# A change to a kernel

A Trainium2 kernel in raw Bass. Each change is traced through the code before it is run; then its result is given, and at the end why.

## The inputs

From the reference program:

~~~python
kernel_name = 'mk_recurrent_d1_jaxref_r8_8e566e'
~~~

The reference program's inputs, by name, type and shape:

~~~text
L0_attn_inputs: float32 [8, 512, 128]
L0_attn_W_qkv: float32 [128, 4096]
L0_attn_W_out: float32 [2048, 128]
L0_ffn_gate_w: float32 [128, 8]
L0_ffn_gate_b: float32 [8]
L0_ffn_w1: float32 [8, 128, 512]
L0_ffn_b1: float32 [8, 512]
L0_ffn_w2: float32 [8, 512, 128]
L0_ffn_b2: float32 [8, 128]
~~~

## The kernel

This version passes the check below. Parts that the changes do not touch are left out, as marked.

~~~python
from contextlib import ExitStack
import numpy as np
import concourse.bass as bass
from concourse import mybir
F32 = mybir.dt.float32
F16 = mybir.dt.float16
U32 = mybir.dt.uint32
BF16 = mybir.dt.bfloat16
ALU = mybir.AluOpType
ACT = mybir.ActivationFunctionType
AX_X = mybir.AxisListType.X
P = 128
NB, SEQ, D = 8, 512, 128
TOK = NB * SEQ
NT = TOK // P
QT = SEQ // P
E, FF = 8, 512
FC = FF // P
HQ, HKV, DH = 32, 16, 64
WS = 64.0
EPS = 1e-5
BIG = 1e30
GROUPS = [[(0, 0, 0)], [(0, 1, 0), (0, 3, 384)], [(0, 2, 0), (1, 2, 256)], [(1, 0, 0)],
# ... lines 24 to 26 left out
NG = len(GROUPS)
SLOTS = 2
GB = SLOTS * NG
BODIES = NB * HKV // SLOTS
HALF = BODIES // 2
BLK = 256
BT = BLK // P
NBLK = (2 * TOK + E * (BLK - 1)) // BLK
LOAD, STEP, PARTS = 2, 4, 2
WORD = 8
# ... lines 37 to 40 left out
UNROLL = 2
# ... lines 42 to 115 left out
def build(nc, x, w_qkv, w_out, gate_w, gate_b, w1, b1, w2, b2, out):
    slopes = [float(s) for s in alibi_slopes()]
    ctx = ExitStack()
    with ctx:
# ... lines 120 to 123 left out
        X = sb("X", [P, NT, D], F32)
# ... lines 125 to 142 left out
        wo_hi = sb("wo_hi", [P, HKV, D], F16)
        wo_lo = sb("wo_lo", [P, HKV, D], F16)
        mix = sb("mix", [P, NT, D], F32)
        att = sb("att", [P, NT, D], F32)
        b2_row = sb("b2_row", [P, E, D], F16)
# ... lines 148 to 159 left out
        top = sb("top", [P, 8, NT], F32)
        tri32 = sb("tri32", [P, P], F32)
        tri = sb("tri", [P, P], F16)
        chosen = sb("chosen", [P, NT + 1, E], F16)
        ecmp = sb("ecmp", [P, E, E], F32)
        per_e = sb("per_e", [P, 4, E], F32)
        slot_f = sb("slot_f", [P, 2, NT], F32)
        slot_of = sb("slot_of", [P, 2, NT], U32)
        slot_bits = sb("slot_bits", [P, 2, 2, NT], U32)
        blk_f = sb("blk_f", [P, NBLK], F32)
        eights = sb("eights", [1, NBLK // WORD, WORD], F32)
        word_f = sb("word_f", [1, NBLK // WORD], F32)
        blk_word = sb("blk_word", [1, NBLK // WORD], U32)
# ... lines 173 to 185 left out
        scratch, block_no, steps = (route[:, 6 * NT * E + a:6 * NT * E + b].rearrange("p (x y) -> p x y", y=y) for a, b, y in (
# ... lines 187 to 189 left out
        wo_in = wx_hi32[:, E * FC * D - E * D - HKV * D:E * FC * D - E * D]
# ... lines 191 to 194 left out
        SHIFT = ((0, 32), (64, 96))
# ... lines 196 to 198 left out
        V_HI, V_LO = 2, 4 + SLOTS * DH
# ... lines 200 to 214 left out
        y_sb = piece(8).rearrange("p (k t d) -> p k t d", k=2, t=BT)
        slot_x = nc.dram_tensor("slot_x", (NBLK * BLK, 2 * D), F16).ap()
        slot_y = nc.dram_tensor("slot_y", (NBLK * BLK, D), F32).ap()
        outs = ctx.enter_context(nc.psum_tensor("outs", [P, 1024], F32))
# ... lines 219 to 225 stand in the diff
            gated0 gated1 gated2 rd0 rd1 nrm0 nrm1 op acc ta0 ta1 ah0 ah1 al0 al1 rows
            turnc crow0 crow1 copied
            qst0 qst1 kst0 kst1 scales
            qmm0 qmm1 qh0 qh1 ql0 ql1 kmm kh kl vmm vh vl
            fin0 fin1 fin2 outd""".split()
        s = {n: sem("s_" + n) for n in names}
        for step in ("scored", "exp", "lo", "valued"):
            for u in range(NG):
# ... lines 234 to 241 left out
        def need(eng, name, value):
            if not (isinstance(value, int) and value <= 0):
                eng.wait_ge(s[name], value)
        def group_done(eng, step, n, u):
            need(eng, f"{step}{u % NG}", n * SLOTS + u // NG + 1)
        def slot_scored(eng, n, sl):
            group_done(eng, "scored", n, sl * NG + NG - 1)
        bodies_of_half = [0, HALF]
        def one_window(engine_name, tasks, w, lo, hi, phase, late=(), part=None):
            table = ORDER[lo // HALF][engine_name]
            for name, off, at in table:
                n = w + off
                if name[0] not in tasks or name == "O0" and n in late or (isinstance(w, int) and not lo <= n < hi):
                    continue
                if isinstance(w, int) and n == lo and name in AHEAD[engine_name]:
                    continue
                if part is not None and at * part[1] // 100 != part[0]:
                    continue
# ... lines 260 to 269 stand in the diff
                tasks[name[0]](lo, lo % UNROLL, int(name[1:]))
        def enter_bodies(engine_name, tasks, lo, hi):
            bodies_of_half[:] = lo, hi
            for w in (lo - 2, lo - 1):
                one_window(engine_name, tasks, w, lo, hi, w)
        def run_bodies(eng, engine_name, tasks, lo, hi):
            start, end = lo + (max(TWICE) + UNROLL if lo == 0 else 2 * UNROLL), hi - UNROLL
            for w in range(lo, start):
                one_window(engine_name, tasks, w, lo, hi, w)
            with eng.Fori(start // UNROLL, end // UNROLL) as i_:
                for c in range(UNROLL):
                    one_window(engine_name, tasks, i_ * UNROLL + c, lo, hi, c)
            for w in range(end, hi):
                one_window(engine_name, tasks, w, lo, hi, w)
        def leave_bodies(engine_name, tasks, lo, hi, late=()):
# ... lines 285 to 288 left out
        def begin_half(engine_name, tasks, lo, hi, b):
# ... lines 290 to 292 left out
            for i, name in enumerate(names):
                if i == b:
                    tasks[name[0]](lo, lo % UNROLL, int(name[1:]))
            b -= len(AHEAD["PE"])
            each = (blocks - len(AHEAD["PE"])) // 2
            if b >= 0:
                one_window(engine_name, tasks, lo - 2 + b // each, lo, hi, lo + b // each, part=(b % each, each))
        def block_done(eng, step, j, c):
            need(eng, step, j * STEP + c + 1)
        def store_done(eng, j, c):
            need(eng, f"ystore{c % 2}", (j * (STEP // 2) + c // 2 + 1) * 16)
        def fill_part(j, c, g):
            return ((j - FILL_FROM) * STEP + c) * PARTS + g
        stage_of = [stage[:, i, :] for i in range(NSTG)]
        SPLITS = [
# ... lines 308 to 316 stand in the diff
        def wx_chunk(w, n):
            return w[:, bass.ds(n, 1), :, :].rearrange("p g a d -> p (g a d)")
        def split_hi(i):
            name, src, hi, _ = SPLITS[i]
            nc.scalar.wait_ge(s[name], 16)
            nc.scalar.activation(hi, src, ACT.Copy, scale=WS).then_inc(s["whi"], 1)
        def split_lo(i):
            _, src, hi, lo = SPLITS[i]
# ... lines 325 to 332 stand in the diff
            return a.unsqueeze(2).to_broadcast([P, NT, E])
        ev = eidx[:, :].unsqueeze(1).to_broadcast([P, NT, E])
        RANK = E * FC
        M_ps, S_ps, O_ps, G_ps = ps[0:2], ps[2:4], ps[4:6], ps[6:8]
        def bank_of(name):
            users_of = G_USERS[bodies_of_half[0] // HALF]
            return next(G_ps[b] for b, users in enumerate(users_of) if name in [user for user, _ in users])
        def bank_free(n, name):
            users = next(users for users in G_USERS[bodies_of_half[0] // HALF] if name in [user for user, _ in users])
            i = [user for user, _ in users].index(name)
            for back in range(1, len(users) + 1):
                user, off = users[i - back]
                body = n + off - users[i][1] - (1 if back > i else 0)
                if isinstance(body, int) and not bodies_of_half[0] <= body < bodies_of_half[1]:
                    continue
                last_reader = {"Q0": "ql0", "Q1": "ql1", "K0": "kl", "V0": "vl", "O0": "acc", "C0": f"crow{SLOTS - 1}"}[user]
                need(nc.tensor, last_reader, body + 1)
                return
        LAST = NT - QT
        PIECES = [(0, LAST // 2), (LAST // 2, LAST), (LAST, NT)]
        def out_chunk(v, c):
            t0, t1 = PIECES[c]
            return v[:, t0:t1, :].rearrange("p t d -> p (t d)")
        def finish(eng, c):
            need(eng, "silu", c + 1)
            eng.wait_ge(s["acc"], BODIES if c == 2 else BODIES - PAIRS)
            eng.wait_ge(s["xend"], 64)
            a, g, xx = (out_chunk(v, c) for v in (att, mix, X))
# ... lines 361 to 367 stand in the diff
            if n < FIRST_SENT:
                return []
            t = n - FIRST_SENT + len([b for b in TWICE if b <= n])
            more = [(t - 1, UNROLL, TWICE.index(n))] if n in TWICE else []
            return more + [(t, n % UNROLL, (n - FIRST_SENT) // UNROLL)]
# ... lines 373 to 377 left out
        def v_bank():
            return bank_of("V0")[:, :].rearrange("p (t c) -> p t c", t=QT)
# ... lines 380 to 395 left out
        def _(sp):
# ... lines 397 to 404 left out
            sp.dma_start(gw[:, 0:E], gate_w).then_inc(s["sm"], 16)
            sp.dma_start(gb[:, :], gate_b.rearrange("(a e) -> a e", a=1).to_broadcast([P, E])).then_inc(s["sm"], 16)
            sp.dma_start(b1_in[:, :], b1.rearrange("e (c p) -> (e c) p", p=P)).then_inc(s["sm"], 16)
            for r in (0, 32):
                sp.dma_start(b2_in[r:r + 1, :], b2.rearrange("(a e) d -> a (e d)", a=1)).then_inc(s["sm"], 16)
            sp.dma_start(wo_in.rearrange("p (j d) -> p j d", d=D),
                         w_out.rearrange("(j p) d -> p j d", p=P)).then_inc(s["wo"], 16)
# ... lines 412 to 414 left out
            def stack_queries(n, _, sl):
# ... lines 416 to 419 left out
                for h in range(2):
                    hi, lo = (q_raw[sl][DH * h:DH * h + DH, part, :] for part in range(2))
                    sp.dma_start(q_st[sl][h][0:DH, :, :], hi.unsqueeze(1).to_broadcast([DH, 2, SEQ]))\
                      .then_inc(s[f"qst{sl}"], 16)
                    sp.dma_start(q_st[sl][h][DH:2 * DH, 0, :], lo).then_inc(s[f"qst{sl}"], 16)
            def stack_keys(n, par, sl):
# ... lines 426 to 430 left out
                hi, to = raw[:, 0, :], k_st[par][sl]
                sp.dma_start(to[DH:2 * DH, 0, :], hi).then_inc(s[f"kst{sl}"], 16)
# ... lines 433 to 450 left out
            sp.wait_ge(s["attz"], 1)
# ... lines 452 to 472 left out
            for at in range(UNROLL):
                sp.wait_ge(s[f"sent{at}"], (HALF - FIRST_SENT) // UNROLL * 32)
            sp.wait_ge(s[f"sent{UNROLL}"], len(TWICE) * 32)
# ... lines 476 to 494 left out
            for c, (t0, t1) in enumerate(PIECES):
                sp.wait_ge(s[f"fin{c}"], 1)
                sp.dma_start(ot[:, t0:t1, :], X[:, t0:t1, :]).then_inc(s["outd"], 16)
            sp.wait_ge(s["outd"], 16 * len(PIECES))
        @block.gpsimd
        def _(pool):
# ... lines 501 to 507 left out
            pool.affine_select(out=kmask[:, :], in_=kmask[:, :], compare_op=ALU.is_ge, fill=-BIG,
                               base=SEQ - P, pattern=[[-1, SEQ]], channel_multiplier=1).then_inc(s["consts"], 1)
# ... lines 510 to 513 left out
            def row(ins):
                nonlocal rows
                rows += 1
                ins.then_inc(s["rows"], 1)
# ... lines 518 to 540 left out
            pool.iota(eidx[:, :], [[1, E]], base=0, channel_multiplier=0,
                      allow_small_or_imprecise_dtypes=True).then_inc(s["consts"], 1)
            pool.memset(b2_row[:, :, :], 0.0).then_inc(s["consts"], 1)
            pool.memset(ones[:, :], 1.0).then_inc(s["consts"], 1)
# ... lines 545 to 551 left out
            for i in range(WORD):
                pool.memset(eights[:, :, i:i + 1], float(E ** i))
            pool.memset(chosen[:, NT, :], 0.0).then_inc(s["consts"], 1)
            pool.iota(steps[:, :, :], [[0, E], [BLK, TOK // BLK]], base=0, channel_multiplier=0,
                      allow_small_or_imprecise_dtypes=True).then_inc(s["consts"], 1)
            pool.iota(ecmp[:, :, :], [[1, E], [-1, E]], base=0, channel_multiplier=0,
                      allow_small_or_imprecise_dtypes=True).then_inc(s["consts"], 1)
            pool.iota(block_no[:, :, :], [[1, NBLK], [0, E]], base=0, channel_multiplier=0,
                      allow_small_or_imprecise_dtypes=True).then_inc(s["consts"], 1)
            pool.memset(tri32[:, :], 1.0).then_inc(s["small"], 1)
            pool.wait_ge(s["small"], 3)
            pool.affine_select(out=tri32[:, :], in_=tri32[:, :], compare_op=ALU.is_ge, fill=0.0,
                               base=-1, pattern=[[1, P]], channel_multiplier=-1).then_inc(s["small"], 1)
# ... lines 565 to 585 stand in the diff
                for t, at, used in sent_with(n, par):
                    if isinstance(t, int) and (t, k) == (0, 0):
                        pool.wait_ge(s["routed"], 1)
                        pool.wait_ge(s["zeros"], 16 * ZERO_DMAS)
                    need(pool, f"sent{at}", used * 32)
                    if k == 0:
                        pool.wait_ge(s["rhi"], t + 1)
                        pool.tensor_tensor(row_now[at][:, D:2 * D], mix[:, bass.ds(t, 1), :].rearrange("p a d -> p (a d)"),
                                           row_now[at][:, 0:D], ALU.subtract).then_inc(s["ready0"], 1)
# ... lines 595 to 615 left out
            def lo_part(n, _, u):
                group_done(pool, "exp", n, u)
                r = u % NG
                pool.tensor_tensor(t_lo[r], t_p[r], upper(t_p[r]), ALU.subtract).then_inc(s[f"lo{u % NG}"], 1)
            def weights_lo(n, _par, _):
                pool.wait_ge(s["w_hi"], n + 1)
                pool.tensor_tensor(wx_chunk(wx_lo, n), wx_raw[:, :, :].rearrange("p a d -> p (a d)"),
                                   wx_chunk(wx_hi, n), ALU.subtract).then_inc(s["w_lo"], 1)
            def add_expert(n, par, _):
                t = n - HALF
                for k in range(2):
                    pool.wait_ge(s[f"weighed{k}"], t + 1)
                m = mix[:, bass.ds(t, 1), :].rearrange("p a d -> p (a d)")
# ... lines 629 to 635 stand in the diff
            fetches = {"L": lo_part, "I": fetch_ready, "D": fetch, "G": add_expert}
            enter_bodies("POOL", fetches, HALF, BODIES)
            run_bodies(pool, "POOL", fetches, HALF, BODIES)
            leave_bodies("POOL", fetches, HALF, BODIES)
            finish(pool, 0)
        @block.tensor
        def _(pe):
# ... lines 643 to 646 left out
            def turn_inputs(q):
                for t in range(q * QT, (q + 1) * QT):
                    if q == 0 or t % 2 == 0:
                        pe.wait_ge(s["xnD"], t + 1 if q == 0 else QT + (t - QT) // 2 + 1)
                    else:
                        pe.wait_ge(s["xnA"], (t - QT) // 2 + 1)
                    mm = pe.transpose(x_bank(q)[:, (t % QT) * P:(t % QT + 1) * P], mix[:, t, :], ident[:, :])
                mm.then_inc(s["xtr"], 1)
            def queries(n, _, sl):
                bank_free(n, f"Q{sl}")
                if isinstance(n, int) and n == 0:
                    pe.wait_ge(s["wlo"], Q_PART + 1)
# ... lines 659 to 662 left out
            def keys(n, _par, _):
                bank_free(n, "K0")
                if isinstance(n, int) and n == 0:
                    pe.wait_ge(s["wlo"], K_PART + 1)
                    pe.wait_ge(s["xlo"], 1)
# ... lines 668 to 671 left out
            def vals(n, _par, _):
                bank_free(n, "V0")
                if isinstance(n, int) and n == 0:
                    pe.wait_ge(s["wlo"], V_PART + 1)
# ... lines 676 to 678 left out
                for t in range(QT):
                    tok = slice(t * P, (t + 1) * P)
                    mm = three(bank_of("V0")[:, tok], x_hi[:, tok], x_lo[:, tok], wv_hi[:, w], wv_lo[:, w])
                mm.then_inc(s["vmm"], 1)
            def rough(n, par, j):
# ... lines 684 to 691 left out
                if isinstance(n, int) and n == 0 and j == 0:
                    pe.wait_ge(s["xlo"], NB)
                for i, c0 in ROUNDS[r]:
                    w = (i + 1) * P
                    for h in range(2):
                        head = slice(DH * h, DH * h + DH)
                        mm = pe.matmul(M_ps[h][:, c0:c0 + w], q_raw[sl][head, 0, i * P:(i + 1) * P],
                                       k_st[par][sl][head, 0, 0:w], start=True, stop=True)
                mm.then_inc(s[f"rough{sl}"], 1)
            def turn_shifts(n, par, _):
# ... lines 702 to 705 left out
                for i in range(QT):
                    mm = pe.matmul(bank_of("C0")[:, i * P:(i + 1) * P], spread[par][:, i, :], ident16[:, :],
                                   start=True, stop=True)
                mm.then_inc(s["turnc"], 1)
            def scores(n, par, u):
# ... lines 711 to 729 left out
                pe.matmul(d, late_k[late, :], late_q[late, LATE:P].unsqueeze(1).to_broadcast([P - LATE - 1, len(first), P - LATE]),
                          start=False, stop=True, skip_group_check=True).then_inc(s[f"scored{u % NG}"], 1)
            def values(n, par, u):
# ... lines 733 to 740 left out
                lo = slice(V_LO + sl * DH, V_LO + (sl + 1) * DH)
                for h, kt, c0 in GROUPS[r]:
# ... lines 743 to 745 left out
                    for i in range(kt, QT):
                        d = O_ps[h][:, i * (DH + 1):(i + 1) * (DH + 1)]
                        c = slice(c0 + (i - kt) * P, c0 + (i - kt + 1) * P)
# ... lines 749 to 751 left out
                        pe.matmul(d[:, OUT_COL[sl]:OUT_COL[sl] + DH], p_hi, v[:, lo], start=False, stop=False,
                                  skip_group_check=True)
                        mm = pe.matmul(d, t_lo[r][:, c], v[:, with_one], start=False,
                                       stop=(closes and i == QT - 1), skip_group_check=True)
# ... lines 756 to 761 stand in the diff
                    for t in range(QT):
                        tok = slice(t * P, (t + 1) * P)
                        mm = three(bank_of("O0")[:, tok], aT[par][sl][:, tok],
                                   aT[par][sl][:, (QT + t) * P:(QT + t + 1) * P],
                                   wo_hi[:, j, :].rearrange("p a d -> p (a d)"),
                                   wo_lo[:, j, :].rearrange("p a d -> p (a d)"),
                                   start=(sl == 0 and t == 0), stop=(sl == SLOTS - 1), shared_bank=True)
                mm.then_inc(s["op"], 1)
# ... lines 770 to 772 left out
            turn_inputs(0)
            bodies_of_half[:] = 0, HALF
            keys(0, 0, 0)
            queries(0, 0, 0)
            queries(0, 0, 1)
# ... lines 778 to 798 stand in the diff
                rank = ps[4][:, RANK:RANK + (NT + 1) * E]
                pe.matmul(rank, tri[:, :], chosen[:, :, :].rearrange("p t e -> p (t e)"), start=True, stop=False,
                          skip_group_check=True)
                for t in range(NT):
                    mm = pe.matmul(rank[:, (t + 1) * E:].rearrange("p (t e) -> p t e", e=E), ones[:, :],
# ... lines 804 to 811 stand in the diff
            pe.wait_ge(s["w_lo"], HALF)
            def hidden(j, c, e, g):
                if g == 0:
                    need(pe, f"xload{c // LOAD % 2}", (j + c // STEP + 1) * 16)
# ... lines 816 to 818 left out
                for i in range(FC // PARTS):
                    w = bass.ds(e * FC + g * (FC // PARTS) + i, 1)
                    mm = three(S_ps[g][:, i * BLK:(i + 1) * BLK].rearrange("p (k q) -> p k q", k=BT),
                               wx_hi[:, w, 0, :].rearrange("p a d -> p (a d)"),
                               wx_lo[:, w, 0, :].rearrange("p a d -> p (a d)"), x_hi, x_lo)
                mm.then_inc(s[f"hmm{g}"], 1)
            def down(j, c, e, g):
# ... lines 826 to 832 left out
                for f in range(g * (FC // PARTS), (g + 1) * (FC // PARTS)):
                    w = bass.ds(e * FC + f, 1)
                    for t in range(BT):
                        cols = slice(f * BLK + t * P, f * BLK + (t + 1) * P)
                        mm = three(y[:, t * D:(t + 1) * D], h_hi[:, c % 2, cols], h_lo[:, c % 2, cols],
# ... lines 838 to 840 left out
                if g == PARTS - 1:
                    mm.then_inc(s["ymm"], 1)
# ... lines 843 to 846 left out
            def number(b):
                if b % WORD == 0:
                    pe.reg_load(word[b // WORD % 2], blk_word[0:1, b // WORD:b // WORD + 1])
                pe.reg_alu(expert[b % 4], word[b // WORD % 2], 3 * (b % WORD), ALU.logical_shift_right)
                pe.reg_alu(expert[b % 4], expert[b % 4], E - 1, ALU.bitwise_and)
            def step_of(j, c, g):
                b = j * STEP + c
                if b + 1 < NBLK:
                    hidden(j, c + 1, expert_of(b + 1), g)
# ... lines 856 to 861 stand in the diff
                hidden(0, 0, expert_of(0), g)
            for sl in range(SLOTS):
                pe.wait_ge(s[f"al{sl}"], HALF)
# ... lines 865 to 886 left out
            for g in range(PARTS):
                pe.wait_ge(s[f"gelu{g}"], NBLK)
            pe.wait_ge(s["yout"], NBLK)
# ... lines 890 to 892 left out
        def _(act):
            def roots(k, t0, t1):
                act.wait_ge(s["var"], k + 1)
                act.activation(rs[:, 1, t0:t1], rs[:, 0, t0:t1], ACT.Sqrt).then_inc(s["rstd"], 1)
            def turned_hi(q):
                act.wait_ge(s["xtr"], q + 1)
                act.copy(xT_hi[:, q * SEQ:(q + 1) * SEQ], x_bank(q)).then_inc(s["xhi"], 1)
            def norm_odd(q):
                for t in range(q * QT + 1, (q + 1) * QT, 2):
                    act.activation(mix[:, t, :], X[:, t, :], ACT.Identity, bias=rs[:, 4, t:t + 1],
                                   scale=rs[:, 2, t:t + 1]).then_inc(s["xnA"], 1)
            def q_hi(n, _, sl):
# ... lines 905 to 907 left out
                act.activation(q_raw[sl][:, 0, :], bank_of(f"Q{sl}")[:, :], ACT.Copy,
                               scale=qscale[:, kv_head(n, sl)]).then_inc(s[f"qh{sl}"], 1)
# ... lines 910 to 915 left out
            def v_hi_part(n, par, _):
                act.wait_ge(s["vmm"], n + 1)
                group_done(act, "valued", n - 2, GB - 1)
                act.activation(v_sp[par][:, :, V_HI:V_HI + SLOTS * DH], v_bank(),
                               ACT.Copy, scale=1.0 / WS).then_inc(s["vh"], 1)
            def gates(c):
                g = out_chunk(mix, c)
                act.activation(g, g, ACT.Silu).then_inc(s["silu"], 1)
            def out_hi(n, _, sl):
                final = isinstance(n, int) and (n, sl) == (BODIES - 1, 1)
                if final:
                    act.wait_ge(s["added"], NT)
# ... lines 928 to 931 left out
                if isinstance(n, int) and (n, sl) == (HALF, 0):
                    for k in range(2):
                        act.wait_ge(s[f"ystore{k}"], NBLK // 2 * 16)
# ... lines 935 to 937 left out
            def shifts(n, _, sl):
                act.wait_ge(s["turnc"], n + 1)
                group_done(act, "scored", n - 1, sl * NG + NG - 1)
                for h in range(2):
                    ins = act.copy(q_st[sl][h][DH:DH + 1, 1, :], bank_of("C0")[SHIFT[sl][h]:SHIFT[sl][h] + 1, :])
                ins.then_inc(s[f"crow{sl}"], 1)
            def exponentials(n, _, u):
# ... lines 945 to 949 left out
                for h, c0, c1 in parts:
                    e = act.activation(t_p[r][:, c0:c1], S_ps[u % 2][:, c0:c1], ACT.Exp,
                                       scale=slope[:, bass.ds(pair_index(n) * 2 * SLOTS + sl * 2 + h, 1)])
                e.then_inc(s[f"exp{r}"], 1)
            def weigh(n, par, k):
# ... lines 955 to 958 left out
                act.activation(to, y, ACT.Copy, scale=top[:, 6 + k, bass.ds(t, 1)]).then_inc(s[f"weighed{k}"], 1)
            def weights_hi(n, _par, _):
# ... lines 961 to 963 left out
                act.activation(raw, raw, ACT.Copy, scale=WS).then_inc(s["w_hi"], 1)
            def send_hi(n, par, _):
# ... lines 966 to 976 left out
            act.wait_ge(s["wlo"], V_PART + 1)
# ... lines 978 to 982 left out
            roots(1, QT, NT)
            act.preload_act_table(ACT.Exp)
            act.wait_ge(s["norm"], 1)
            norm_odd(1)
            for q in range(1, NB):
# ... lines 988 to 1006 stand in the diff
            def number(b):
                if b % WORD == 0:
                    act.reg_load(word[b // WORD % 2], blk_word[0:1, b // WORD:b // WORD + 1])
                act.reg_alu(expert[b % 2], word[b // WORD % 2], 3 * (b % WORD), ALU.logical_shift_right)
                act.reg_alu(expert[b % 2], expert[b % 2], E - 1, ALU.bitwise_and)
            def gelus(j, c, g):
# ... lines 1013 to 1015 left out
                for i in range(FC // PARTS):
                    f = g * (FC // PARTS) + i
                    ins = act.activation(h32[:, c % 2, f * BLK:(f + 1) * BLK], S_ps[g][:, i * BLK:(i + 1) * BLK],
                                         ACT.Gelu, bias=b1T[:, bass.ds(e * FC + f, 1)], scale=1.0 / WS)
                ins.then_inc(s[f"gelu{g}"], 1)
                if g == 0 and j * STEP + c + 1 < NBLK:
                    number(j * STEP + c + 1)
            def outputs(j, c):
                block_done(act, "ymm", j, c)
# ... lines 1025 to 1030 stand in the diff
                    gelus(0, c, g)
                if c == 1:
                    act.wait_ge(s["ta0"], HALF * 16)
                if c > 0:
# ... lines 1035 to 1054 left out
        def _(dve):
            nvec = 0
            def small(ins):
                nonlocal nvec
                nvec += 1
                ins.then_inc(s["stat"], 1)
                dve.wait_ge(s["stat"], nvec)
            for h in range(HQ):
                rows = slice(64 * (h % 2), 64 * (h % 2) + 64)
                dve.memset(qscale[rows, h // 2:h // 2 + 1], DH ** -0.5 / WS / slopes[h]).then_inc(s["scales"], 1)
            def statistics(t0, t1):
                nonlocal nvec
                for t in range(t0, t1):
                    dve.wait_ge(s[f"x{t // 8}"], 16)
                    dve.bn_stats(stats[:, t, :], X[:, t, :]).then_inc(s["stat"], 1)
                    nvec += 1
            def scales_of(k, t0, t1):
                dve.wait_ge(s["stat"], nvec)
                for t in range(t0, t1):
                    ins = dve.bn_aggr(mv[:, t, :], stats[:, t, :])
                small(ins)
                r = [rs[:, i, t0:t1] for i in range(5)]
                dve.tensor_scalar(r[0], mv[:, t0:t1, 1], EPS, None, ALU.add).then_inc(s["var"], 1)
                dve.wait_ge(s["rstd"], k + 1)
                small(dve.reciprocal(r[2], r[1]))
                small(dve.tensor_tensor(r[3], r[2], r[2], ALU.mult))
                small(dve.tensor_tensor(r[3], r[3], r[0], ALU.mult))
                small(dve.tensor_scalar(r[3], r[3], -0.5, 1.5, ALU.mult, ALU.add))
                small(dve.tensor_tensor(r[2], r[2], r[3], ALU.mult))
                if k == 1:
                    dve.scalar_tensor_tensor(out=r[4], in0=mv[:, t0:t1, 0], scalar=-1.0, in1=r[2], op0=ALU.mult,
                                             op1=ALU.mult).then_inc(s["norm"], 1)
            def norm_tiles(tiles):
                for t in tiles:
                    dve.tensor_scalar(mix[:, t, :], X[:, t, :], mv[:, t, 0:1], rs[:, 2, t:t + 1],
                                      ALU.subtract, ALU.mult).then_inc(s["xnD"], 1)
            def turned_lo(q):
# ... lines 1092 to 1103 stand in the diff
                    dve.wait_ge(s["gate"], 1)
# ... lines 1105 to 1158 stand in the diff
                                            ALU.logical_shift_left))
# ... lines 1160 to 1165 stand in the diff
                dve.nop(nofuse=True)
                if j < 2:
                    need(dve, "turnc", n - UNROLL + 1)
                    dve.nop(nofuse=True)
                for i, c0 in ROUNDS[r]:
                    w = (i + 1) * P
                    ins = dve.tensor_tensor_reduce(
                        junk[h][:, c0:c0 + w], M_ps[h][:, c0:c0 + w], kmask[:, SEQ - w:SEQ], -1.0 / 1024, 3e38,
                        ALU.add, ALU.min, spread[par][:, i, SHIFT[sl][h]:SHIFT[sl][h] + 1])
                ins.then_inc(s[f"peak{sl}{h}"], 1)
            def q_lo(n, _, sl):
                dve.wait_ge(s[f"qh{sl}"], n + 1)
                dve.scalar_tensor_tensor(
                    out=q_raw[sl][:, 1, :], in0=bank_of(f"Q{sl}")[:, :], scalar=qscale[:, kv_head(n, sl)],
                    in1=q_raw[sl][:, 0, :], op0=ALU.mult, op1=ALU.subtract).then_inc(s[f"ql{sl}"], 1)
# ... lines 1181 to 1185 left out
            def v_lo_part(n, par, _):
                dve.wait_ge(s["vh"], n + 1)
                dve.scalar_tensor_tensor(
                    out=v_sp[par][:, :, V_LO:VW], in0=v_bank(),
                    scalar=1.0 / WS, in1=v_sp[par][:, :, V_HI:V_HI + SLOTS * DH],
                    op0=ALU.mult, op1=ALU.subtract).then_inc(s["vl"], 1)
            def out_lo(n, _, sl):
                dve.wait_ge(s[f"ah{sl}"], n + 1)
                dve.tensor_tensor(by_head(a16[sl][:, SEQ:2 * SEQ]), values_of(sl), by_head(a16[sl][:, 0:SEQ]),
                                  ALU.subtract).then_inc(s[f"al{sl}"], 1)
            def normalise(n, _, sl):
                group_done(dve, "valued", n, sl * NG + NG - 1)
                dve.reciprocal(rden[:, sl, :, :], sums[:, :, :, DEN_COL[sl]]).then_inc(s[f"rd{sl}"], 1)
# ... lines 1199 to 1202 left out
            def accumulate(n, _par, _):
# ... lines 1204 to 1207 left out
                dve.scalar_tensor_tensor(out=a, in0=bank_of("O0")[:, :], scalar=1.0 / WS, in1=a, op0=ALU.mult,
                                         op1=ALU.add).then_inc(s["acc"], 1)
# ... lines 1210 to 1224 left out
            statistics(4 * QT, NT)
            q_lo(0, 0, 1)
            scales_of(1, QT, NT)
            v_lo_part(0, 0, 0)
            norm_tiles(range(QT, 2 * QT, 2))
            for q in range(1, NB):
                if q + 1 < NB:
                    norm_tiles(range((q + 1) * QT, (q + 2) * QT, 2))
                if q == 2:
                    dve.wait_ge(s["sm"], 80)
                    small(dve.tensor_scalar(gw[:, E:2 * E], gw[:, 0:E], WS, None, ALU.mult))
                    small(dve.tensor_copy(gw16[:, 0, :], gw[:, E:2 * E]))
# ... lines 1237 to 1246 stand in the diff
            def parts(j, c, g):
                cols = slice(g * HID // PARTS, (g + 1) * HID // PARTS)
                block_done(dve, f"gelu{g}", j, c)
                block_done(dve, "ymm", j, c - 2)
                dve.tensor_copy(h_hi[:, c % 2, cols], h32[:, c % 2, cols]).then_inc(s["hhi"], 1)
                dve.wait_ge(s["hhi"], (j * STEP + c) * PARTS + g + 1)
                dve.tensor_tensor(h_lo[:, c % 2, cols], h32[:, c % 2, cols], h_hi[:, c % 2, cols], ALU.subtract)                   .then_inc(s[f"hlo{g}"], 1)
# ... lines 1254 to 1289 left out
~~~

## The check

Each version is built for the chip and then run in the instruction-level simulator with its race detector on. The run must end, and the outputs must be finite and agree with the reference within bounds. A version can fail by a data race, a semaphore race, a deadlock, NaN or inf, wrong values, a read of memory that it has not written, or a refusal by the build. The simulator fills memory that was never written with NaN and refuses most reads of bytes that still belong to an earlier tile.

## Change 1, to the kernel above

~~~diff
--- before.py
+++ after.py
@@ -219,7 +219,7 @@
         ps = [ctx.enter_context(nc.psum_tensor(f"ps{i}", [P, 512], F32))[:, :] if i not in (4, 5)
               else outs[:, (i - 4) * 512:(i - 3) * 512] for i in range(8)]
         names = """x0 x1 x2 x3 wq0 wq1 wo sm ident consts small
-            stat rstd norm xnD xnA xtr xhi xlo b1tr b1 gate gate_w whi wlo attz var topexp gap silu
+            stat rstd norm xnD xnA xtr xhi xlo b1tr b1 gate gate_w whi wlo wo_hi wo_lo numbered attz var topexp gap silu
             picked ranked kept routed zeros ready0 ready1 rhi sent0 sent1 sent2 got00 got01 got10 got11 weighed0 weighed1 added
             w_in w_hi w_lo xend
             xload0 xload1 hmm0 hmm1 gelu0 gelu1 hhi hlo0 hlo1 ymm yout ystore0 ystore1
@@ -260,10 +260,12 @@
                 tasks[name[0]](n, (phase + off) % UNROLL, int(name[1:]))
                 if "Y" in tasks and isinstance(n, int) and (name, n) in FIRST_ONES[engine_name]:
                     tasks["Y"](FIRST_ONES[engine_name].index((name, n)))
-        FIRST_ONES = {"DVE": [("B1", 0), ("B3", 0), ("B5", 0), ("B3", 1), ("B5", 1), ("N0", 0), ("B3", 2), ("B5", 2),
-                              ("N0", 1), ("B3", 3), ("B5", 3)],
-                      "PE": [("V0", 1)], "ACT": [("E4", 0)]}
-        CHOICES = 3
+        FIRST_ONES = {"DVE": [("B1", 0), ("B3", 0), ("B5", 0), ("B7", 0), ("B9", 0), ("B11", 0),
+                              ("B3", 1), ("B5", 1), ("B7", 1), ("B9", 1), ("N0", 0), ("B11", 1),
+                              ("N0", 4), ("N0", 6), ("N0", 8)],
+                      "PE": [("C0", 0)], "ACT": [("C1", 0)],
+                      "POOL": [("L1", 0), ("L4", 0), ("L7", 0), ("L1", 1), ("L4", 3), ("L4", 4), ("L4", 5), ("L4", 6), ("L4", 7)]}
+        CHOICES = 6
         def go_ahead(engine_name, tasks, lo, hi):
             bodies_of_half[:] = lo, hi
             for name in AHEAD[engine_name]:
@@ -308,9 +310,9 @@
             ("wq1", stage_of[1][:, 0:HKV * DH], wk_hi[:, :], wk_lo[:, :]),
             ("wq1", stage_of[1][:, HKV * DH:CH], wv_hi[:, :], wv_lo[:, :]),
             ("wq0", stage_of[0], wq_hi[:, :], wq_lo[:, :]),
-            ("wo", wo_in, wo_hi[:, :, :].rearrange("p j d -> p (j d)"), wo_lo[:, :, :].rearrange("p j d -> p (j d)")),
         ]
-        K_PART, V_PART, Q_PART, O_PART = range(len(SPLITS))
+        K_PART, V_PART, Q_PART = range(len(SPLITS))
+        O_STEPS = 4
         ZERO = NBLK * BLK // P * 2 * D
         ZERO_ROW = NT * 2 * D
         ZERO_DMAS = -(-ZERO // ZERO_ROW)
@@ -325,8 +327,6 @@
             nc.vector.wait_ge(s["whi"], i + 1)
             nc.vector.scalar_tensor_tensor(out=lo, in0=src, scalar=WS, in1=hi, op0=ALU.mult, op1=ALU.subtract)\
                 .then_inc(s["wlo"], 1)
-        def weights_split(eng):
-            eng.wait_ge(s["wlo"], len(SPLITS))
         L, t1, one1, L2, one2, cw = (lg[:, i, :, :] for i in range(6))
         rank_of, total_of = L, t1[:, 0, :]
         def over_e(a):
@@ -361,7 +361,7 @@
             eng.tensor_tensor(a, a, g, ALU.mult).then_inc(s[f"gated{c}"], 1)
             eng.wait_ge(s[f"gated{c}"], 1)
             eng.tensor_tensor(xx, xx, a, ALU.add).then_inc(s[f"fin{c}"], 1)
-        FIRST_SENT, TWICE = 4, (7, 10, 13, 16)
+        FIRST_SENT, TWICE = 2, (5, 8)
         def sent_with(n, par):
             if not isinstance(n, int):
                 return [(n, par, (n - FIRST_SENT) // UNROLL)]
@@ -565,21 +565,32 @@
             pool.wait_ge(s["small"], 4)
             pool.tensor_copy(tri[:, :], tri32[:, :]).then_inc(s["consts"], 1)
             pool.memset(att[:, :, :], 0.0).then_inc(s["attz"], 1)
-            pool.wait_ge(s["sm"], 80)
-            pool.wait_ge(s["consts"], 9)
             b2v = b2_in[:, :].rearrange("p (e d) -> p e d", d=D)
-            done = 4
-            def in_turn(ins):
-                nonlocal done
-                done += 1
+            def in_between(k):
+                if k < O_STEPS:
+                    c = slice(k * HKV * D // O_STEPS, (k + 1) * HKV * D // O_STEPS)
+                    hi, lo = (w[:, :, :].rearrange("p j d -> p (j d)")[:, c] for w in (wo_hi, wo_lo))
+                    pool.wait_ge(s["wo_hi"], 1)
+                    pool.tensor_tensor(lo, wo_in[:, c], hi, ALU.subtract).then_inc(s["wo_lo"], 1)
+                    return
+                k -= O_STEPS
+                if k == 0:
+                    pool.wait_ge(s["sm"], 80)
+                    pool.wait_ge(s["consts"], 9)
+                row = 32 * (k % 4 // 2)
+                v = b2v[row:row + 1]
+                pool.wait_ge(s["small"], 4 + k)
+                body = FIRST_ONES["POOL"][k + O_STEPS][1]
+                group_done(pool, "lo", body, NG - 1)
+                if k == 4:
+                    lo = b2_row[32:33, :, :]
+                    ins = pool.tensor_tensor(lo, b2v[32:33], lo, ALU.subtract)
+                elif k % 2 == 0:
+                    ins = pool.tensor_scalar(v, v, WS, 1.0, ALU.mult, ALU.mult)
+                else:
+                    ins = pool.tensor_copy(b2_row[row:row + 1, :, :], v)
                 ins.then_inc(s["small"], 1)
-                pool.wait_ge(s["small"], done)
-            for row in (0, 32):
-                v = b2v[row:row + 1]
-                in_turn(pool.tensor_scalar(v, v, WS, 1.0, ALU.mult, ALU.mult))
-                in_turn(pool.tensor_copy(b2_row[row:row + 1, :, :], v))
-            lo = b2_row[32:33, :, :]
-            in_turn(pool.tensor_tensor(lo, b2v[32:33], lo, ALU.subtract))
+                pool.wait_ge(s["small"], 5 + k)
             def indices(t, k, par):
                 pool.tensor_copy(slot_now[k][par][:, :], slot_of[:, k, bass.ds(t, 1)]).then_inc(s[f"ready{k}"], 1)
             def send_ready(n, par, k):
@@ -629,7 +640,7 @@
                 pool.tensor_tensor(m, m, y_now[1][par][:, :], ALU.add).then_inc(s["added"], 1)
             sends = {"L": lo_part, "I": send_ready, "D": send, "W": weights_lo}
             enter_bodies("POOL", sends, 0, HALF)
-            run_bodies(pool, "POOL", sends, 0, HALF)
+            run_bodies(pool, "POOL", {**sends, "Y": in_between}, 0, HALF)
             leave_bodies("POOL", sends, 0, HALF)
             for k in range(2):
                 pool.wait_ge(s[f"ystore{k}"], NBLK // 2 * 16)
@@ -756,6 +767,8 @@
                 mm.then_inc(s[f"valued{u % NG}"], 1)
             def project(n, par, _):
                 bank_free(n, "O0")
+                if isinstance(n, int) and n == 0:
+                    pe.wait_ge(s["wo_lo"], O_STEPS)
                 for sl in range(SLOTS):
                     need(pe, f"ta{sl}", (n + 1) * 16)
                     j = bass.ds(pair_index(n) * SLOTS + sl, 1)
@@ -778,21 +791,29 @@
             vals(0, 0, 0)
             pe.wait_ge(s["sm"], 80)
             pe.transpose(ps[4][:, 0:E * FC], b1_in[:, :], ident[0:E * FC, 0:E * FC]).then_inc(s["b1tr"], 1)
-            for q in range(1, NB):
-                if q > 4:
-                    pe.wait_ge(s["xlo"], q - 3)
-                turn_inputs(q)
-            pe.wait_ge(s["gate_w"], 1)
-            pe.wait_ge(s["xlo"], NB)
-            for t in range(NT):
+            def gate_products(q):
+                pe.wait_ge(s["xlo"], q + 1)
+                for t in range(q * QT, (q + 1) * QT):
+                    gate_product(t)
+            def gate_product(t):
                 d = ps[5][:, t * E:(t + 1) * E]
                 tok = slice(t * P, (t + 1) * P)
                 pe.matmul(d, xT_hi[:, tok], gw16[:, 0, :], start=True, stop=False)
                 pe.matmul(d, xT_hi[:, tok], gw16[:, 1, :], start=False, stop=False)
                 pe.matmul(d, xT_lo[:, tok], gw16[:, 1, :], start=False, stop=False)
                 mm = pe.matmul(d, xT_lo[:, tok], gw16[:, 0, :], start=False, stop=True)
-            mm.then_inc(s["gate"], 1)
-            enter_bodies("PE", tasks, 0, HALF)
+                if t == NT - 1:
+                    mm.then_inc(s["gate"], 1)
+            for q in range(1, NB):
+                if q > 4:
+                    pe.wait_ge(s["xlo"], q - 3)
+                turn_inputs(q)
+                if q == 4:
+                    pe.wait_ge(s["gate_w"], 1)
+                if q >= 4:
+                    gate_products(q - 4)
+            for q in range(NB - 4, NB):
+                gate_products(q)
             def ranks(_):
                 pe.wait_ge(s["picked"], 1)
                 pe.wait_ge(s["b1"], 1)
@@ -804,8 +825,8 @@
                                    chosen[:, t, :].unsqueeze(1).to_broadcast([P, NT - t, E]),
                                    start=False, stop=(t == NT - 1), skip_group_check=True)
                 mm.then_inc(s["ranked"], 1)
-            weights_split(pe)
-            run_bodies(pe, "PE", {**tasks, "Y": ranks}, 0, HALF)
+            enter_bodies("PE", {**tasks, "Y": ranks}, 0, HALF)
+            run_bodies(pe, "PE", tasks, 0, HALF)
             leave_bodies("PE", tasks, 0, HALF, late=LATE_O)
             for u in range(GB):
                 group_done(pe, "exp", HALF - 1, u)
@@ -856,6 +877,7 @@
                 down(j, c, expert_of(b), g)
                 if g == 0 and b + 2 < NBLK:
                     number(b + 2)
+            pe.wait_ge(s["numbered"], 1)
             for b in range(2):
                 number(b)
             for g in range(PARTS):
@@ -988,19 +1010,20 @@
                 if q + 1 < NB:
                     norm_odd(q + 1)
                 turned_hi(q)
-            split_hi(O_PART)
+            act.wait_ge(s["wo"], 16)
+            act.activation(wo_hi[:, :, :].rearrange("p j d -> p (j d)"), wo_in, ACT.Copy, scale=WS)
+            act.activation(wo_in, wo_in, ACT.Copy, scale=WS).then_inc(s["wo_hi"], 1)
             act.wait_ge(s["b1tr"], 1)
             act.copy(b1T[:, :], ps[4][:, 0:E * FC]).then_inc(s["b1"], 1)
-            enter_bodies("ACT", tasks, 0, HALF)
-            act.wait_ge(s["gap"], 1)
-            act.activation(top[:, 5, :], top[:, 4, :], ACT.Exp).then_inc(s["topexp"], 1)
-            weights_split(act)
-            act.wait_ge(s["consts"], 9)
             def keep_ranks(_):
                 act.wait_ge(s["ranked"], 1)
                 act.copy(rank_of, ps[4][:, RANK:RANK + NT * E].rearrange("p (t e) -> p t e", e=E)).then_inc(s["kept"], 1)
                 act.copy(total_of, ps[4][:, RANK + NT * E:RANK + (NT + 1) * E]).then_inc(s["kept"], 1)
-            run_bodies(act, "ACT", {**tasks, "W": weights_hi, "R": send_hi, "Y": keep_ranks}, 0, HALF)
+            enter_bodies("ACT", {**tasks, "Y": keep_ranks}, 0, HALF)
+            act.wait_ge(s["gap"], 1)
+            act.activation(top[:, 5, :], top[:, 4, :], ACT.Exp).then_inc(s["topexp"], 1)
+            act.wait_ge(s["consts"], 9)
+            run_bodies(act, "ACT", {**tasks, "W": weights_hi, "R": send_hi}, 0, HALF)
             leave_bodies("ACT", {**tasks, "W": weights_hi, "R": send_hi}, 0, HALF)
             word = [act.alloc_register(f"act_word{k}") for k in range(2)]
             expert = [act.alloc_register(f"act_expert{k}") for k in range(2)]
@@ -1025,6 +1048,7 @@
                 store_done(act, j, c - 2)
                 act.copy(y_sb[:, c % 2, :, :].rearrange("p t d -> p (t d)"), O_ps[c % 2][:, 0:BT * D])                   .then_inc(s["yout"], 1)
             act.preload_act_table(ACT.Gelu)
+            act.wait_ge(s["numbered"], 1)
             number(0)
             for c in range(STEP):
                 for g in range(PARTS):
@@ -1092,12 +1116,12 @@
                 dve.wait_ge(s["xhi"], q + 1)
                 cols = slice(q * SEQ, (q + 1) * SEQ)
                 dve.tensor_tensor(xT_lo[:, cols], x_bank(q), xT_hi[:, cols], ALU.subtract).then_inc(s["xlo"], 1)
-            def pick(src, val, idx, hot):
+            def of_value(src, val):
                 small(dve.tensor_reduce(val, src, AX_X, ALU.max))
                 small(dve.tensor_tensor(t1, src, over_e(val), ALU.is_lt))
+            def of_index(idx):
                 small(dve.scalar_tensor_tensor(out=t1, in0=t1, scalar=float(E), in1=ev, op0=ALU.mult, op1=ALU.add))
                 small(dve.tensor_reduce(idx, t1, AX_X, ALU.min))
-                small(dve.tensor_tensor(hot, ev, over_e(idx), ALU.is_equal))
             def choose(k):
                 if k == 0:
                     dve.wait_ge(s["consts"], 9)
@@ -1105,54 +1129,50 @@
                     small(dve.scalar_tensor_tensor(out=L, in0=ps[5][:, 0:NT * E].rearrange("p (t e) -> p t e", e=E),
                                                    scalar=1.0 / WS, in1=gb[:, :].unsqueeze(1).to_broadcast([P, NT, E]),
                                                    op0=ALU.mult, op1=ALU.add))
-                    pick(L, top[:, 0, :], top[:, 1, :], one1)
+                    small(dve.tensor_reduce(top[:, 0, :], L, AX_X, ALU.max))
                 elif k == 1:
+                    small(dve.tensor_tensor(t1, L, over_e(top[:, 0, :]), ALU.is_lt))
+                    of_index(top[:, 1, :])
+                elif k == 2:
+                    small(dve.tensor_tensor(one1, ev, over_e(top[:, 1, :]), ALU.is_equal))
                     small(dve.scalar_tensor_tensor(out=L2, in0=one1, scalar=-3e38, in1=L, op0=ALU.mult, op1=ALU.add))
-                    pick(L2, top[:, 2, :], top[:, 3, :], one2)
+                elif k == 3:
+                    of_value(L2, top[:, 2, :])
+                elif k == 4:
+                    of_index(top[:, 3, :])
                 else:
+                    small(dve.tensor_tensor(one2, ev, over_e(top[:, 3, :]), ALU.is_equal))
+                    dve.tensor_tensor(chosen[:, 0:NT, :], one1, one2, ALU.add).then_inc(s["picked"], 1)
                     dve.tensor_tensor(top[:, 4, :], top[:, 2, :], top[:, 0, :], ALU.subtract).then_inc(s["gap"], 1)
-                    dve.tensor_tensor(chosen[:, 0:NT, :], one1, one2, ALU.add).then_inc(s["picked"], 1)
             blocks, first, end, first_slot = (per_e[:, i, :] for i in range(4))
             over = scratch[:, 0:TOK // BLK * E].rearrange("p (e j) -> p e j", e=E)
             before = scratch[:, 0:E * E].rearrange("p (e f) -> p e f", e=E)
             ended = scratch[:, :].rearrange("p (b e) -> p b e", e=E)
             def route(k):
                 if k == 0:
-                    dve.wait_ge(s["topexp"], 1)
-                    small(dve.tensor_scalar(top[:, 6, :], top[:, 5, :], WS, WS, ALU.mult, ALU.add))
-                    small(dve.reciprocal(top[:, 6, :], top[:, 6, :]))
-                    small(dve.tensor_tensor(top[:, 7, :], top[:, 6, :], top[:, 5, :], ALU.mult))
-                elif k == 1:
                     dve.wait_ge(s["kept"], 2)
                     small(dve.tensor_scalar(ecmp[:, :, :], ecmp[:, :, :], 0.0, None, ALU.is_gt))
                     small(dve.tensor_tensor(over, total_of.unsqueeze(2).to_broadcast([P, E, TOK // BLK]), steps[:, :, :],
                                             ALU.is_gt))
                     small(dve.tensor_reduce(blocks, over, AX_X, ALU.add))
-                elif k == 2:
+                elif k == 1:
                     small(dve.tensor_tensor(before, blocks.unsqueeze(1).to_broadcast([P, E, E]), ecmp[:, :, :], ALU.mult))
                     small(dve.tensor_reduce(first, before, AX_X, ALU.add))
                     small(dve.tensor_tensor(end, first, blocks, ALU.add))
                     small(dve.tensor_scalar(first_slot, first, float(BLK), None, ALU.mult))
-                elif k == 3:
-                    small(dve.tensor_tensor(ended, block_no[:, :, :], end.unsqueeze(1).to_broadcast([P, NBLK, E]), ALU.is_ge))
-                    small(dve.tensor_reduce(blk_f[:, :], ended, AX_X, ALU.add))
-                    small(dve.tensor_scalar(blk_f[:, :], blk_f[:, :], E - 1.0, None, ALU.min))
-                elif k == 4:
-                    small(dve.tensor_tensor(eights[:, :, :], eights[:, :, :],
-                                            blk_f[0:1, :].rearrange("p (a b) -> p a b", b=WORD), ALU.mult))
-                    small(dve.tensor_reduce(word_f[:, :], eights[:, :, :], AX_X, ALU.add))
-                    small(dve.tensor_copy(blk_word[:, :], word_f[:, :]))
+                elif k == 2:
                     small(dve.tensor_tensor(cw, rank_of,
                                             first_slot.unsqueeze(1).to_broadcast([P, NT, E]), ALU.add))
-                elif k == 5:
-                    for k, one in enumerate((one1, one2)):
-                        small(dve.tensor_tensor(t1, cw, one, ALU.mult))
-                        small(dve.tensor_reduce(slot_f[:, k, :], t1, AX_X, ALU.add))
-                elif k == 6:
+                    small(dve.tensor_tensor(t1, cw, one1, ALU.mult))
+                    small(dve.tensor_reduce(slot_f[:, 0, :], t1, AX_X, ALU.add))
+                elif k == 3:
+                    small(dve.tensor_tensor(t1, cw, one2, ALU.mult))
+                    small(dve.tensor_reduce(slot_f[:, 1, :], t1, AX_X, ALU.add))
                     small(dve.tensor_copy(slot_of[:, :, :], slot_f[:, :, :]))
+                elif k == 4:
                     small(dve.tensor_scalar(slot_bits[:, 0, :, :], slot_of[:, :, :], 7, LOAD * BT - 1, ALU.logical_shift_right,
                                             ALU.bitwise_and))
-                else:
+                elif k == 5:
                     small(dve.tensor_scalar(slot_bits[:, 1, :, :], slot_of[:, :, :], P - 1, 2, ALU.bitwise_and,
                                             ALU.logical_shift_left))
                     small(dve.tensor_scalar(slot_of[:, :, :], slot_of[:, :, :], 9, 9, ALU.logical_shift_right,
@@ -1160,6 +1180,20 @@
                     small(dve.tensor_tensor(slot_of[:, :, :], slot_of[:, :, :], slot_bits[:, 0, :, :], ALU.bitwise_or))
                     dve.tensor_tensor(slot_of[:, :, :], slot_of[:, :, :], slot_bits[:, 1, :, :], ALU.bitwise_or)\
                        .then_inc(s["routed"], 1)
+                elif k == 6:
+                    dve.wait_ge(s["topexp"], 1)
+                    small(dve.tensor_scalar(top[:, 6, :], top[:, 5, :], WS, WS, ALU.mult, ALU.add))
+                    small(dve.reciprocal(top[:, 6, :], top[:, 6, :]))
+                    small(dve.tensor_tensor(top[:, 7, :], top[:, 6, :], top[:, 5, :], ALU.mult))
+                elif k == 7:
+                    small(dve.tensor_tensor(ended, block_no[:, :, :], end.unsqueeze(1).to_broadcast([P, NBLK, E]), ALU.is_ge))
+                    small(dve.tensor_reduce(blk_f[:, :], ended, AX_X, ALU.add))
+                    small(dve.tensor_scalar(blk_f[:, :], blk_f[:, :], E - 1.0, None, ALU.min))
+                else:
+                    small(dve.tensor_tensor(eights[:, :, :], eights[:, :, :],
+                                            blk_f[0:1, :].rearrange("p (a b) -> p a b", b=WORD), ALU.mult))
+                    small(dve.tensor_reduce(word_f[:, :], eights[:, :, :], AX_X, ALU.add))
+                    dve.tensor_copy(blk_word[:, :], word_f[:, :]).then_inc(s["numbered"], 1)
             def peaks(n, par, j):
                 sl, r, h = round_of(j)
                 dve.wait_ge(s[f"rough{sl}"], n * NR + r + 1)
@@ -1237,10 +1271,8 @@
                     dve.tensor_tensor(gw16[:, 1, :], gw[:, E:2 * E], gw16[:, 0, :], ALU.subtract)\
                        .then_inc(s["gate_w"], 1)
                 turned_lo(q)
-            split_lo(O_PART)
             dve.wait_ge(s["attz"], 1)
             enter_bodies("DVE", {**tasks, "Y": choose}, 0, HALF)
-            weights_split(dve)
             dve.wait_ge(s["zeros"], 16 * ZERO_DMAS)
             run_bodies(dve, "DVE", {**tasks, "Y": lambda k: route(k - CHOICES)}, 0, HALF)
             leave_bodies("DVE", tasks, 0, HALF, late=LATE_O)
~~~

### Trace

1. The hunks, in order.
- `names`: new semaphores `wo_hi`, `wo_lo`, `numbered`.
- `FIRST_ONES`: DVE grows to 15 entries, PE moves to `("C0", 0)`, ACT to `("C1", 0)`, POOL gets 9 entries; `CHOICES = 6`.
- `SPLITS` loses the `wo` entry; `O_STEPS = 4`; `weights_split` is removed.
- `FIRST_SENT, TWICE = 2, (5, 8)`: affects `sent{at}`, `row_now`, the start of the `Fori` loop.
- Pool: the `b2_in`/`b2_row` chain moves into `in_between`, which also writes `wo_lo`; semaphores `small`, `sm`, `consts`, `lo{u}`.
- `project` waits `wo_lo >= 4` at body 0.
- PE: gate products into `ps[5]` interleave with `turn_inputs`; `ranks` (`ps[4]`) moves into `enter_bodies`; new `numbered` wait.
- ACT: two activations replace `split_hi(O_PART)`, writing `wo_hi`, then `wo_in` in place; `keep_ranks` moves into `enter_bodies`; new `numbered` wait.
- DVE: `pick` is split over six `choose` steps, `route` is reordered over nine steps, `blk_word` increments `numbered`; `split_lo(O_PART)` is removed.

2. The new ACT pair. The lines are:
`act.activation(wo_hi[...], wo_in, ACT.Copy, scale=WS)`
`act.activation(wo_in, wo_in, ACT.Copy, scale=WS).then_inc(s["wo_hi"], 1)`
The first reads `wo_in` (128 × 2048 elements, HKV·D = 16·128) after `act.wait_ge(s["wo"], 16)`, which orders it behind the DMA. It carries no increment. The second writes the same 2048 columns, with no wait before it. Is the write ordered behind the first instruction's read? The Trainium skill, "PSUM — Partial Sum Buffer", states that the ScalarE queue is strict FIFO; "ScalarE: Activation LUTs" states that back-to-back activations overlap by about 93 ns. Both streams ascend at one element per cycle, so the write of column 0 trails the read of column 0 by a whole instruction. Still, no semaphore links the two, and this write-after-read is a race candidate that a detector may report. The pool's read of `wo_hi` also depends on the second instruction's increment standing for the first one's completion.

3. Pool steps k = 0..3. Slices are 512 columns: 0:512, 512:1024, 1024:1536, 1536:2048. Each waits `wo_hi >= 1` and computes 64·w − f16(64·w), the same value as the removed `split_lo`. All operands are in SBUF, legal for GpSimd. Four increments give `wo_lo = 4`, met by `project` at n = 0. They follow L1, L4 and L7 of body 0 and L1 of body 1; `project(0)` therefore needs `exp` of body 1, unit 1, to be reachable before O0 of body 0 on PE. `ORDER` is left out. The removed `weights_split` waits on PE, ACT and DVE covered `wo_lo` and the release of `wo_in`, which lies inside `wx_hi32`. The writer of that chunk is `weights_hi`, whose waits (961 to 963) are left out. `wo_in` ends E·D = 1024 words before the end of the region, so it belongs to late chunks, written many bodies after body 1.

4. Pool steps k = 0..4 after subtraction. `small` stands at 4 on entry. k=0: row 0, scale, waits 4, leaves 5. k=1: row 0 copy, 6. k=2: row = 32·(2//2) = 32, scale, 7. k=3: row 32 copy, 8. k=4: subtract on partition 32, 9. Each ends in `wait_ge(small, 5 + k)`, which orders the chain as `in_turn` did. The new `group_done(pool, "lo", body, NG - 1)` waits `lo{NG-1} >= 2·body + 1`, a count reached only with the pool's own `lo_part(body, u = NG-1)`. The DVE names B1..B11 and GB = 2·NG suggest NG = 6, so this is L5 of that body, while the step fires straight after L4 of the same body. If L5 stands after L4 in `ORDER["POOL"]`, the pool waits on an instruction it has not issued, which is a hang. `GROUPS` and `ORDER` are left out, so NG and that order are not settled by printed lines; with NG ≤ 5 the wait is met by L4 or earlier. The question stays open.

5. Loop start and the hooks. `start = 0 + max(TWICE) + UNROLL = 10`. Hooks fire only for integer n. The latest are `("N0", 8)` on DVE and `("L4", 7)` on pool, which need window 8 − off ≤ 9 and window 7 − off ≤ 9; the offset is in `ORDER`. `numbered` is incremented once in `route(8)`, index 14 − 6 = 8, and PE and ACT wait for 1 before `number`. That closes the read of `blk_word`, provided the hook fires.

6. Send counts. Tiles sent: n = 2..31 gives 30, plus 2 for `TWICE`, 32 = NT. n=2: t=0. n=5: t=4 with extra 3. n=8: t=8 with extra 7. For n ≥ 10 the dynamic branch returns t = n, and the static formula gives n − 2 + 2 = n; they agree. SP waits (32−2)//2·32 = 480 per parity (15 bodies each) and 2·32 = 64 on `sent2`. The first send waits `routed`, raised by `route(5)` at index 11, `("B11", 1)`, which must precede the pool's body 2; `route(0)` needs `kept = 2` from ACT after C1 of body 0. DVE indices 0..5 must fall in `enter_bodies` (the `choose` hook) and 6.. in `run_bodies`; a mismatch would call the wrong function, and `ORDER` decides it.

7. Gate products. `gate_products(q)` waits `xlo >= q + 1`, which implies `xhi`, and `gate_w` is awaited at q = 4 before the first call. DVE raises `gate_w` at q = 2 without needing later PE work, so no cycle forms. Each group of four matmuls closes before the next `start=True` in `ps[5]`. Does an interleaved transpose or a reader of `x_bank(q)` share bank 5? `x_bank` is left out. The wait `xlo >= q − 3` for q > 4 shows a rotation of four banks; `ps[4]` holds `b1tr`. Nothing printed places it on `ps[5]`.

8. `ranks` earlier. It waits `picked` and `b1`, so the ACT read of `ps[4]` is finished. `ps[4]` and `ps[5]` are `O_ps`: `values` of body 0 writes them, and ACT's `keep_ranks` reads `ps[4]`. ACT issues those copies after C1 of body 0, so exponentials issued later gate `values` only indirectly. DVE's read of `ps[5]` precedes `picked`. ACT's `gap` wait now follows `keep_ranks`; DVE raises both in `choose(5)` without needing ACT's `topexp`, so no cycle there.

9. DVE reordering. `t1` carries from `of_value` (k=3) into `of_index` (k=4) with `small` waits. `total_of` aliases `t1[:, 0, :]`: ACT writes it after `ranked`, hence after `picked`; `route(0)` reads it before `route(2)` overwrites `t1`. `cw` reads `rank_of` after `kept`. `top[:, 6:8]` is written at body 4 and read by `weigh` in the second half. `scratch` reuse in k=7 follows completed `small` steps.

10. Weighing. Counts, values and the send arithmetic close. Open: the same-engine write over `wo_in` with no semaphore after the read (step 2), present on every schedule and met before any body runs; the pool's self-wait on `lo{NG-1}` (step 4), later and dependent on unseen tables. The `wo_in` pair is the earliest access that printed lines leave unordered, so the forecast is a data race, with a pass next and a hang third.

Verdict before the run: it fails with a data race (chance of passing: 40 in 100).

### Result

The version failed with a data race.

~~~text
RaceCondition: Serialization hazard (Pool instruction with Q7 core 2 reading SBUF partitions 32-47 then Pool instruction with Q7 core 0 reading SBUF partitions 32-47): the earlier instruction completes at semaphore $143 >= 32 and engine Pool has only waited for $143 >= 0 when the current instruction issues; two Q7 cores both reading, or both writing, the same 16 SBUF partitions at the same time can corrupt data and hang the Pool engine (seen on trn2 hardware). Make the Pool engine wait for the earlier instruction's completion before it issues the current one.
Earlier instruction:
I-1500 :  PL DMACopy out=[dt.float16@slot_x_set:[[256, 10240], [1, 256]]] in=[dt.float16@row_now2_set:[[256, 128], [1, 256]], dt.uint32@slot_now12_set:[[1, 128], [1, 1]], R[Pool_last_index_1498]] queue=qPoolDynamic mode=Copy oob_is_err=True cce_op=AluOpType.bypass single_packet=False ant_dge_precooked=False  update:S[s_sent2]+=16
Current instruction:
I-1521 :  PL TensorScalarPtr wait:S[s_lo4]>=11 out=[dt.float32@wx_hi_set+134144:[[4096, 1], [1, 1024]]] in=[dt.float32@wx_hi_set+134144:[[4096, 1], [1, 1024]], 64, 1] op0=AluOpType.mult reverse0=False op1=AluOpType.mult reverse1=False apply_transpose=False is_tensor_scalar_addr=False is_scalar_tensor_tensor=False is_tensor_tensor_scan=False negate_second_output=False  update:S[s_small]++1
~~~

## Trying a fix

The earlier instruction is a scatter from `row_now2`, the extra send of body 5. Its second 16 brings `sent2` to 32, and Pool has waited for 0. The current one waits `lo4 >= 11`, which is body 5 with NG = 5: `in_between` k = 2, the scale of `b2_in` row 32. Its operand starts at partition 32, so Q7 core 0 reads 32-47 while core 2 may still read them for the scatter. `lo4` orders Pool compute but no DMA. The change moved this chain from before the bodies to bodies 3 to 7, past FIRST_SENT. Steps 3 and 4 start at row 32 too. All three need every scatter issued so far complete, on all three `sent` counters. A Python tally at each issue gives exact counts whatever `ORDER` says and keeps the spreading; row 0 needs none.

~~~diff
--- before.py
+++ after.py
@@ -583,4 +583,7 @@
                 body = FIRST_ONES["POOL"][k + O_STEPS][1]
                 group_done(pool, "lo", body, NG - 1)
+                if row:
+                    for at, count in issued.items():
+                        need(pool, f"sent{at}", count)
                 if k == 4:
                     lo = b2_row[32:33, :, :]
@@ -639,5 +642,12 @@
                 m = mix[:, bass.ds(t, 1), :].rearrange("p a d -> p (a d)")
                 pool.tensor_tensor(m, m, y_now[1][par][:, :], ALU.add).then_inc(s["added"], 1)
-            sends = {"L": lo_part, "I": send_ready, "D": send, "W": weights_lo}
+            issued = {at: 0 for at in range(UNROLL + 1)}
+            per_send = 32 // len({name for name, _, _ in ORDER[0]["POOL"] if name[0] == "D"})
+            def send_counted(n, par, k):
+                send(n, par, k)
+                if isinstance(n, int):
+                    for _, at, _ in sent_with(n, par):
+                        issued[at] += per_send
+            sends = {"L": lo_part, "I": send_ready, "D": send_counted, "W": weights_lo}
             enter_bodies("POOL", sends, 0, HALF)
             run_bodies(pool, "POOL", {**sends, "Y": in_between}, 0, HALF)
~~~

Before each row-32 step Pool waits for all scatters it has issued, so no Q7 core still reads 32-47. The counts include only issued DMAs, which need nothing later from Pool, so no hang should follow. The tally assumes each D task sends its equal share of the 32 per tile; `send` is left out. The main risk is a second fault behind this one. Chance of passing: 77 in 100.

The patched version failed with a data race.

~~~text
RaceCondition: Serialization hazard (Pool instruction with Q7 core 2 reading SBUF partitions 32-47 then Pool instruction with Q7 core 0 reading SBUF partitions 32-47): the earlier instruction completes at semaphore $142 >= 96 and engine Pool has only waited for $142 >= 64 when the current instruction issues; two Q7 cores both reading, or both writing, the same 16 SBUF partitions at the same time can corrupt data and hang the Pool engine (seen on trn2 hardware). Make the Pool engine wait for the earlier instruction's completion before it issues the current one.
Earlier instruction:
[cut]
~~~

### A second try, on top of the first

The first try had the right cause, but its patch fell short. The message is now about `$142`, one below `sent2` in `names`, so `sent1`; the two instructions are cut. `sent1` stands at 32 after body 3, 64 after body 5 and 96 after body 7. `send_ready` of body 7 waits only (7 - 2) // 2 * 32 = 64. The current instruction is then likely step k = 4, which fires after L4 of body 7. It subtracts on `b2v[32:33]` and `b2_row[32:33]`, but `row = 32 * (k % 4 // 2)` gives 0 for k = 4, since 4 % 4 = 0. The patch's `if row:` therefore skipped the waits there, while k = 2 and k = 3 got them. The guard has to take all three steps that start at partition 32, which is k >= 2.

~~~diff
--- before.py
+++ after.py
@@ -583,5 +583,5 @@
                 body = FIRST_ONES["POOL"][k + O_STEPS][1]
                 group_done(pool, "lo", body, NG - 1)
-                if row:
+                if k >= 2:
                     for at, count in issued.items():
                         need(pool, f"sent{at}", count)
~~~

Step 4 now waits for every scatter issued up to it, likely `sent1 >= 96`, so all three instructions that start at partition 32 are covered. Steps 2 and 3 keep the waits they had. The counts name only issued DMAs, so no deadlock should arise. What remains is a fault in a part that the two stopped runs had not reached, such as the `numbered` hook or the reuse of `wo_in`. Chance of passing: 84 in 100.

The patched version passed the check.

The first message shows the missing wait at k = 2, and the last patch, which adds waits at k = 4 alone, bears it out there. For k = 3 it follows from the operands at partition 32; no run tested that step's waits alone. The patched version was not run on a chip. The patch cures this and keeps the hooks, but Pool work behind these waits no longer overlaps the scatters issued before them. The first try's "Before each row-32 step Pool waits" was false for k = 4. "exact counts whatever `ORDER` says" also rested on a guess at left-out `send`. No run tested the `sent0` wait alone.

## Why change 1 failed

The rule comes from the message: two different Q7 cores may not both read, or both write, the same 16 partitions at once, whatever tensors they touch. The Trainium skill, "GPSIMD Engine Reference", states that consecutive Pool instructions are no barrier between cores. Before the change the chain ran ahead of `enter_bodies("POOL", sends, ...)`, so no send had been issued. The message reports corruption and hangs on trn2.

The trace in hindsight. Right outcome by a wrong cause. Step 10 decided it on step 2's ACT pair over `wo_in`; those lines stand unchanged in the patched version, so the checker accepts them, which settles nothing about the chip. Step 4 traced the faulty chain but tested only `small` and `lo`, not the sends in flight. Step 4 is false in "suggest NG = 6, so this is L5": `s_lo4>=11` gives NG = 5, the awaited instruction is L4 itself, and the suspected self-wait hang is settled as absent. Step 3 is false in "so it belongs to late chunks": `wo_in` is words 1024 to 3071 of 4096, which are chunks 8 to 23 of the 32 that `wx_chunk` indexes, and the last 1024 words hold `b2_in`, as the offset in the first message shows (134144 = 32·4096 + 3072). Step 6's counts (480, 64) recount correctly. Steps 3 to 7 rested on left-out `ORDER`, `GROUPS`, `x_bank` or the waits of `weights_hi`.

To carry over. When a Pool compute instruction is moved, list the Pool instructions and Pool-issued DMAs that can be in flight together with it. Its Q7 cores are counted from the start partition of the operand (here 32). Where a different core of one in the list would read, or write, the same 16 partitions as it does, Pool must wait for the earlier one's completion before it issues the later, even when the tensors differ. Take the start partition from the operands themselves: here `row` is 0 at k = 4 although the operands start at 32.
